# A change to a kernel

A Trainium2 kernel in raw Bass. Each change is traced through the code before it is run; then its result is given, and at the end why.

## The inputs

The reference program's inputs, by name, type and shape:

~~~text
x: float32 [1, 512, 512]
ctx_1024: float32 [1, 8192, 512]
itok_BxS_0_4095: int32 [1, 512]
itok_BxS2_1_4095: int32 [1, 8192]
L0_xattn_W_q: float32 [512, 512]
L0_xattn_b_q: float32 [512]
L0_xattn_W_kv: float32 [512, 1024]
L0_xattn_b_kv: float32 [1024]
L0_xattn_W_o: float32 [512, 512]
L0_xattn_b_o: float32 [512]
L0_attn_w_qkv: float32 [512, 1536]
L0_attn_w_o: float32 [512, 512]
L0_attn_log_scale: float32 [16]
L0_ffn_router_w: float32 [32, 512]
L0_ffn_router_bias: float32 [32]
L0_ffn_gate_w: float32 [32, 128, 512]
L0_ffn_up_w: float32 [32, 128, 512]
L0_ffn_down_w: float32 [32, 512, 128]
L0_ffn_sgate_w: float32 [512, 512]
L0_ffn_sup_w: float32 [512, 512]
L0_ffn_sdown_w: float32 [512, 512]
~~~

## The kernel

This version passes the check below. Parts that the changes do not touch are left out, as marked.

~~~python
# ... lines 1 to 3 stand in the diff
import concourse.bass as bass
from concourse import mybir
F32 = mybir.dt.float32
F32R = mybir.dt.float32r
I32 = mybir.dt.int32
ALU = mybir.AluOpType
ACT = mybir.ActivationFunctionType
AX = mybir.AxisListType.X
T = 512
D = 512
NKEY = 8192
NCH = 16
NE = 36
SCALE = 1.0 / math.sqrt(32.0)
EPS = 1e-5
MAGIC = 12582912.0
INV2PI = 0.15915494309189535
P2A = 6.28125
P2B = 0.0019353071795864769
HALF_PI = 1.5707963267948966
NEG = -1.0e30
class Engine:
    def __init__(self, e, sem):
        self.e, self.sem, self.n, self.seen = e, sem, 0, {}
    def wait(self, *marks):
        for m in marks:
            if m is None:
                continue
            if isinstance(m, list):
                self.wait(*m)
                continue
            sem, value = m
            if self.seen.get(id(sem), 0) < value:
                self.e.wait_ge(sem, value)
                self.seen[id(sem)] = value
    def sig(self, ins):
        self.n += 1
        ins.then_inc(self.sem, 1)
        return (self.sem, self.n)
    def last(self):
        return (self.sem, self.n) if self.n else None
# ... lines 45 to 52 left out
def build(nc, A, out):
    top = ExitStack()
    with top:
        def sem(name):
            return top.enter_context(nc.semaphore(name))
        PE = Engine(nc.tensor, sem("pe_done"))
        DV = Engine(nc.vector, sem("dve_done"))
        AC = Engine(nc.scalar, sem("act_done"))
        PL = Engine(nc.gpsimd, sem("pool_done"))
        SP = Engine(nc.sync, sem("sp_done"))
        lanes = []
        def lane(name):
            lanes.append(Lane(sem(name)))
# ... lines 66 to 71 left out
        def barrier(but=()):
            marks = [x.last() for x in (PE, DV, AC, PL)] + [(l.sem, l.n) for l in lanes if l.n and l not in but]
            for x in (PE, DV, AC, PL, SP):
                x.wait(marks)
        def split(src, hi, lo, ready, free=None, lo_engine=None):
            AC.wait(ready, free)
            m = AC.sig(nc.scalar.copy(hi, src))
            x = lo_engine or DV
            x.wait(ready, free, m)
            return x.sig(x.e.tensor_tensor(lo, src, hi.bitcast(F32), ALU.subtract))
        def mm3(o, lh, ll, rh, rl, nk, first=True, last=True, between=None):
            for k in range(nk):
                for i, (a_, b_) in enumerate(((lh, rh), (lh, rl), (ll, rh))):
                    ins = nc.tensor.matmul(o, a_(k), b_(k), start=first and k + i == 0,
                                           stop=last and k == nk - 1 and i == 2)
# ... lines 87 to 94 left out
        PS = top.enter_context(nc.psum_tensor("PS", [128, 8, 512], F32))
        base, sbp = stack()
        ident = sbp("ident", [128, 128])
        cst = sbp("cst", [128, 48])
        ones = sbp("ones", [128, 32])
        X = sbp("X", [128, 4, 512])
        st6 = sbp("st6", [128, 4, 6])
        mv = sbp("mv", [128, 4, 2])
        rstd = sbp("rstd", [128, 4])
        epst = sbp("epst", [128, 1])
        hpi = sbp("hpi", [128, 1])
# ... lines 106 to 111 left out
        t_const = l_c.dma(SP, ident[:, :], A["c_ident"])
        t_const = l_c.dma(SP, cst[:, :], A["cst"])
        t_ones = DV.sig(nc.vector.memset(ones[:, :], 1.0))
        DV.sig(nc.vector.memset(hpi[:, :], HALF_PI))
        t_eps = DV.sig(nc.vector.memset(epst[:, :], EPS))
        def warm(n, bank):
            for i in range(n):
                nc.tensor.matmul(PS[:, bank, 0:128], ident[:, :], ident[:, :], start=True, stop=True)
        def normalize(src, xn, t, ready):
            DV.wait(ready)
            m = DV.sig(nc.vector.bn_stats(st6[:, t, :], src[:, t, :]))
            DV.wait(m)
            m = DV.sig(nc.vector.bn_aggr(mv[:, t, :], st6[:, t, :]))
            AC.wait(m, t_eps)
            m = AC.sig(nc.scalar.activation(rstd[:, t:t + 1], mv[:, t, 1:2], ACT.Sqrt, bias=epst[:, 0:1]))
            DV.wait(m)
            m = DV.sig(nc.vector.reciprocal(rstd[:, t:t + 1], rstd[:, t:t + 1]))
            DV.wait(m)
            return DV.sig(nc.vector.tensor_scalar(xn[:, t, :], src[:, t, :], mv[:, t, 0:1], rstd[:, t:t + 1],
                                                  ALU.subtract, ALU.mult))
        def transpose_tile(xn, hT, lT, t, ready):
            PE.wait(ready, t_const)
            for c in range(4):
                ins = nc.tensor.transpose(PS[:, 4 + t, c * 128:(c + 1) * 128], xn[:, t, c * 128:(c + 1) * 128], ident[:, :])
            cols = slice(t * 128, (t + 1) * 128)
            return split(PS[:, 4 + t, :].rearrange("p (c n) -> p c n", c=4), hT[:, :, cols], lT[:, :, cols], PE.sig(ins))
        def transpose_split(blk, hT, lT, ready, free=None):
            PE.wait(ready, t_const, free)
            tr = []
            for c in range(4):
                for t in range(4):
                    ins = nc.tensor.transpose(PS[:, c, t * 128:(t + 1) * 128], blk(t, c), ident[:, :])
                tr.append(PE.sig(ins))
            done = []
            for c in range(4):
                done.append(split(PS[:, c, :], hT[:, c, :], lT[:, c, :], tr[c], free))
            return done
        cross, sbc = stack()
        nm = sbc("nm", [128, 16, 4])
        R = [sbc(f"R{i}", [128, 4, 512], F32R) for i in range(4)]
        cs2 = sbc("cs2", [128, 2, 4, 512])
        W0 = [sbc(f"W0{i}", [128, 4, 512]) for i in range(2)]
        o3 = sbc("o3", [128, 512])
# ... lines 155 to 159 left out
        kh = [x_[:, :, 0:512] for x_ in khd]
# ... lines 161 to 169 left out
        def write_parts(q, ln, parts, first=0):
            for i, p_ in enumerate(parts):
                m_ = ln.dma(q, qscr[first + i], p_[:, :, :])
            return m_
        def Qs(p_, ix, cols=slice(0, 512)):
            x_ = (Wh, Wl)[ix // 8]
            o_ = ix % 8 * 512
            return x_[p_, o_ // 1024, o_ % 1024 + cols.start:o_ % 1024 + cols.stop]
        s1b, sbx = stack()
        y = [sbx(f"y{i}", [128, 4, 512]) for i in range(1)]
        yh, yl = R[0:2], R[2:4]
        kr = [sbx(f"kr{i}", [128, 4, 512]) for i in range(2)]
        ks, vo = W0[0], [W0[1]]
        cs = [sbx(f"cs{i}", [128, 2, 512]) for i in range(2)]
        ang, nn = [cs2[:, i, :, :].rearrange("p a b -> p (a b)")[:, 0:1536] for i in range(2)]
        cosv = sbx("cosv", [128, 1536])
        sinv = sbx("sinv", [128, 1536])
        wq, wk, wv, xn, qsw = ks, vo[0], kr[1], qe, cs2[:, 0, :, :]
# ... lines 188 to 226 left out
        for part in (P2A, P2B):
# ... lines 228 to 248 left out
        def cosines():
            AC.wait(opening["abs"], t_eps)
# ... lines 251 to 258 left out
        def layer_norm():
            AC.wait(t_st, t_eps)
# ... lines 261 to 271 left out
        def query_input():
            PE.wait(opening["xn"])
            for t in range(4):
                for c in range(4):
                    ins = nc.tensor.transpose(PS[:, t, c * 128:(c + 1) * 128], xn[:, t, c * 128:(c + 1) * 128], ident[:, :])
                cols = slice(t * 128, (t + 1) * 128)
# ... lines 278 to 291 left out
        def rotate_query(g):
            z, x_ = qsw[:, g, :], qe[:, g, :]
# ... lines 294 to 316 left out
        halves = [(i + 16) % 32 for i in range(32)]
        maxfree, cycle, half = [None] * 3, [0], {}
        bank = [0, [None, None]]
# ... lines 320 to 326 left out
        def load_y(c):
            if c < NCH:
                SP.wait(yhm.get(c - 1), ylm.get(c - 1))
                yin[c] = load_input(c)
        def load_cs(c):
            if c < NCH:
                SP.wait(ropes.get((c - 2, 3)))
# ... lines 334 to 336 left out
        def y_high(c, k):
            AC.wait(yin[c], k_use.get(c - 2))
            yhm[c] = AC.sig(nc.scalar.copy(yh[c % 2][:, k, :], y[0][:, k, :]))
        def y_low(c):
            E = PL if c > 1 else DV
            E.wait(yin[c], k_use.get(c - 2), yhm[c])
# ... lines 343 to 345 left out
        def rope(c, g):
            x, z, ct = kr[c % 2][:, g, :], ks[:, g, :], cs[c % 2]
            DV.wait(kev[c][g], opening["wq"], ropes.get((c - 1, g)))
# ... lines 349 to 355 left out
            E.wait(ropes[c, g], max_last.get(c - 2))
# ... lines 357 to 359 left out
        def key_high(c, g):
            x_ = khd[c % 2]
            AC.wait(ropes[c, g], max_last.get(c - 2), kh_out.get(c - 2))
            khm[c, g] = AC.sig(nc.scalar.copy(x_[:, g, 0:512], kr[c % 2][:, g, :]))
        def key_low(c):
            PL.wait(PL.last(), khm[c, 3], kl_out.get(c - 1), k_use[-1])
# ... lines 366 to 371 left out
        def score_pairs(c, g, qp, which, left, right):
            for t in range(2):
                qt = 2 * qp + t
                for hd in range(4):
                    rows = slice(32 * hd, 32 * hd + 32)
# ... lines 377 to 385 left out
        def larger(c, g, qp, hp, i, b, *marks):
            DV.wait(*marks)
            for j in range(2):
                for t in range(2):
                    m = DV.sig(nc.vector.tensor_tensor_reduce(
                        out=rel[i][:, j, t, :], in0=PS[:, 2 * b + j, t * 256:(t + 1) * 256], in1=rel[i][:, j, t, :],
                        scale=1.0, scalar=NEG, op0=ALU.add, op1=ALU.max,
                        accum_out=mpart[:, 4 * (2 * hp + j) + g, 2 * qp + t, c:c + 1]))
# ... lines 394 to 428 left out
        def maxima_out(g):
            DV.wait(DV.last())
            t_nmg[g] = DV.sig(nc.vector.tensor_reduce(nm[:, g:16:4, :], mpart[:, g:16:4, :, :], AX, ALU.max, negate=True))
        def maxima_rows(g):
            b = 7 if g else 6
            PE.wait(t_nmg[g], bank[1][0], nm_free.get(g - 1))
# ... lines 435 to 445 left out
        def load_k(n):
            g, c, i = n // NCH, n % NCH, n % 3
            if n < NB:
                SP.wait(qk_use.get(n - 3))
# ... lines 450 to 452 left out
        def load_v(n):
            g, c, i = n // NCH, n % NCH, n % 3
            if n < NB:
                SP.wait(pv_use.get(n - 3))
                vin[n] = l_v[i].dma(SP, vt[i], vscr[g, c].rearrange("p (j n) -> p j n", j=4))
        def first_keys():
# ... lines 459 to 463 left out
            PL.wait(PL.last(), max_last[NCH - 2], kh_out[NCH - 2])
            t_k1.append(PL.sig(nc.gpsimd.memset(kp[0][96:97, :, :].bitcast(F32), 1.0)))
        def second_keys():
# ... lines 467 to 470 left out
            PL.wait(PL.last(), kl_out[NCH - 1])
# ... lines 472 to 516 left out
        for c, u in order:
            kev.setdefault(c, [])
            if True:
# ... lines 520 to 542 left out
                if u < 4:
                    AC.wait(kl_m.get(c - 2))
                    m = AC.sig(nc.scalar.activation(kr[c % 2][:, u, :], PS[:, 6 + b, :], ACT.Identity,
                                                    bias=cst[:, 12 + u:13 + u]))
                    kev[c].append(m)
                else:
                    AC.wait(v_out.get(c - 1))
# ... lines 550 to 563 left out
        PL.wait(PL.last(), max_last[NCH - 1], kh_out[NCH - 1])
        t_k1.append(PL.sig(nc.gpsimd.memset(kp[2][96:97, :, :].bitcast(F32), 1.0)))
# ... lines 566 to 570 left out
        acc = [W0, [sb2(f"acc1{i}", [128, 4, 512]) for i in range(2)]]
# ... lines 572 to 575 left out
        on = [sb2("on0", [128, 512]), o3]
        bo = sb2("bo", [128, 512])
        load_k(2)
        t_pos = l_a.dma(SP, n2[:, :], A["c_pos"].to_broadcast([128, 512]))
        t_wo = l_w.dma(SP, acc[1][0][:, :, :], A["wo_x"].rearrange("(k p) n -> p k n", p=128))
        def angle_steps():
            ts, tt = nc.gpsimd.tensor_scalar, nc.gpsimd.tensor_tensor
            yield lambda: ts(pr2[:, :], n2[:, :], cst[:, 2:3], None, ALU.mult)
            for g in range(4):
                a = cs2[:, 1, g, :]
                yield lambda: ts(a, pr2[:, :], ex[:, g:g + 1], None, ALU.mult)
                yield lambda: ts(n2[:, :], a, INV2PI, MAGIC, ALU.mult, ALU.add)
                yield lambda: ts(n2[:, :], n2[:, :], MAGIC, None, ALU.subtract)
                for part in (P2A, P2B):
                    yield lambda: ts(tm2[:, :], n2[:, :], part, None, ALU.mult)
                    yield lambda: tt(a, a, tm2[:, :], ALU.subtract)
                yield lambda: ts(a, a, 3.1415925, -3.1415925, ALU.min, ALU.max)
        PL.wait(t_pos, t_ex)
        steps = angle_steps()
        def angle_step(after):
            for step in itertools.islice(steps, 1):
                PL.wait(PL.last(), after)
                PL.sig(step())
# ... lines 599 to 609 left out
        def denominators(g):
            PE.wait(accm[64 * g + 62], accm[64 * g + 61])
            for i in range(2):
                for hd in range(4):
                    ins = nc.tensor.matmul(PS[32 * hd:32 * hd + 32, 7, :], ones[:, :], acc[g % 2][i][:, hd, :],
                                           start=False, stop=i == 1)
            accfree[g % 2] = final[g] = PE.sig(ins)
        def outputs(g):
            DV.wait(final[g])
            m_ = DV.sig(nc.vector.reciprocal(rec[:, :], DEN))
# ... lines 620 to 622 left out
            m_ = DV.sig(nc.vector.tensor_tensor(o[:, :], o[:, :], rec[:, :], ALU.mult))
            t_ots[g] = m_
            return free
        def output_parts(g):
            o = on[g % 2]
            AC.wait(t_ots[g])
            h_ = AC.sig(nc.scalar.activation(R[0][:, g, :], o[:, :], ACT.Identity, bias=cst[:, 16 + g:17 + g]))
            DV.wait(h_)
            t_ots[g] = DV.sig(nc.vector.scalar_tensor_tensor(R[1][:, g, :], o[:, :], cst[:, 16 + g:17 + g],
                                                             R[0][:, g, :].bitcast(F32), ALU.add, ALU.subtract))
        t_ots = {}
        onm = {}
        def scores(p):
            s, pr = p // 2, p % 2
            n, j = s // 4, s % 4
            g = s // 64
            b = p % 3
            PE.wait(kin[n], t_k1[n % 3], spfree[b], t_qst[g], t_qmx[g])
            for i in range(2):
                hd = 2 * pr + i
                ins = nc.tensor.matmul(PS[:, 2 * b + i, :], kp[n % 3][0:97, hd, j * 128:(j + 1) * 128],
                                       Qs(slice(0, 97), 4 * hd + g), start=True, stop=True)
            m = PE.sig(ins)
            if j == 3:
                qk_use[n] = m
            AC.wait(m, Pfree.get(s - 4), accm.get(s - 4))
            expm[s, pr] = spfree[b] = AC.sig(nc.scalar.activation(
                P[s % 4][:, 2 * pr:2 * pr + 2, :], PS[:, 2 * b:2 * b + 2, :], ACT.Exp, scale=SCALE))
        def add_up(s):
# ... lines 652 to 658 left out
            if nth < 2:
                DV.wait(accfree[g % 2], t_wos if g == 1 else None)
                accm[s] = DV.sig(nc.vector.tensor_copy(a[:, :, :], P[s % 4][:, :, :]))
            else:
                DV.wait(accm[before])
                accm[s] = DV.sig(nc.vector.tensor_tensor(a[:, :, :], a[:, :, :], P[s % 4][:, :, :], ALU.add))
        def values(z):
            n, j = z // 4, z % 4
            g, kt = z // 64, z % 64
            PE.wait(vin[n], expm[z, 0], expm[z, 1])
            if kt == 0:
                PE.wait(onm.get(g - 1))
            for hd in range(4):
                ins = nc.tensor.matmul(PS[32 * hd:32 * hd + 32, 6, :], vt[n % 3][:, j, 32 * hd:32 * hd + 32],
                                       P[z % 4][:, hd, :], start=kt == 0, stop=kt == 63)
            if kt == 63:
                m = PE.sig(ins)
                AC.wait(m)
                AC.wait(t_ots.get(g - 2))
                onm[g] = AC.sig(nc.scalar.copy(on[g % 2][:, :], O))
            if on_pe(kt):
                if kt == 7:
                    PE.wait(dfree)
                for hd in range(4):
                    ins = nc.tensor.matmul(PS[32 * hd:32 * hd + 32, 7, :], ones[:, :], P[z % 4][:, hd, :],
                                           start=kt == 7, stop=False)
            Pfree[z] = pv_use[n] = PE.sig(ins)
            if j == 3:
                load_k(n + 3)
                load_v(n + 3)
                if n < 3:
                    load_queries(n + 1)
                    load_rows(n + 1)
        queue, turn = [], 0
        t_bo = l_c.dma(SP, bo[:, :], A["b_o"].to_broadcast([128, 512]))
        l_qw = lane("l_qw")
        qw = {}
        def after_step(s_):
            if 128 <= s_ < 144 and s_ % 4 == 1:
                PL.wait(t_bo, expm[s_, 1])
                PL.sig(nc.gpsimd.tensor_tensor(X[:, s_ % 16 // 4, :], X[:, s_ % 16 // 4, :], bo[:, :], ALU.add))
            if s_ == 200:
                SP.wait(accfree[0])
                for i in range(2):
                    qw["in"] = l_qw.dma(SP, W0[i][:, :, :],
                                        A["w_qkv"].rearrange("(k p) n -> p k n", p=128)[:, :, i * 512:(i + 1) * 512])
            if s_ == 232:
                AC.wait(PL.last())
                t_abs.append(AC.sig(nc.scalar.activation(cs2[:, 0, :, :], cs2[:, 1, :, :], ACT.Abs)))
        t_abs = []
        for p in range(2 * total):
            scores(p)
            if p % 2:
                add_up(p // 2)
                queue.append(p // 2)
                if p // 2 % 5 == 4 and p // 2 > 20:
                    angle_step(expm[p // 2, 1])
                if p // 2 in (2, 3, 4):
                    maxima_rows(p // 2 - 1)
                after_step(p // 2)
                if p // 2 == 8:
                    t_wos = split(acc[1][0][:, :, :], R[2][:, :, :], R[3][:, :, :], t_wo, None, PL)
            if p % 3 < 2:
                continue
            turn += 1
            for _ in range(1 + (turn % 2 == 0)):
                if len(queue) > 2:
                    z = queue.pop(0)
                    values(z)
                    if z >= 64 and z % 64 == 1:
                        denominators(z // 64 - 1)
                    if z >= 64 and z % 64 == 2:
                        dfree = outputs(z // 64 - 1)
                    if z >= 64 and z % 64 == 6:
# ... lines 733 to 743 stand in the diff
        s2.close()
        two.close()
        me, sbe = stack()
        W = [sbe(f"We{i}", [128, 1536]) for i in range(3)]
        l_e = [lane(f"l_e{i}") for i in range(3)]
        rw = sbe("rw", [128, 4, 32])
        rwh = sbe("rwh", [128, 4, 32], F32R)
        rwl = sbe("rwl", [128, 4, 32], F32R)
        rb = sbe("rb", [128, 32])
        sq, sbq = stack()
# ... lines 754 to 769 stand in the diff
        t_vw = lane("l_vw").dma(SP, at_[:, :, :], wqkv[:, :, 1024:1536])
        l_m = lane("l_m")
        t_mask = l_m.dma(SP, mask[:, :], A["c_mask"])
        l_r = lane("l_router")
        l_r.dma(SP, rw[:, :, :], A["router_w"].rearrange("(k p) n -> p k n", p=128))
        t_rw = l_r.dma(SP, rb[:, :], A["router_b"].to_broadcast([128, 32]))
        wh, wl = ws[0] + [R[2]], ws[1] + [R[3]]
        def out_products(qt, o, ks_, first, last):
            for k in ks_:
                for i, (a_, b_) in enumerate(((0, 2), (0, 3), (1, 2))):
# ... lines 780 to 814 stand in the diff
        t_o3 = DV.sig(nc.vector.scalar_tensor_tensor(R[1][:, 3, :], o3[:, :], cst[:, 19:20], R[0][:, 3, :].bitcast(F32),
                                                     ALU.add, ALU.subtract))
        for qt in range(4):
            out_products(qt, PS[:, qt, :], (0, 1, 2), True, False)
        PE.wait(a, t_o3)
        t_out1 = [PE.sig(out_products(qt, PS[:, qt, :], (3,), False, True)) for qt in range(4)]
        def low_parts(part, src, hi_mark):
            for k in range(4):
                PL.wait(hi_mark)
                m_ = PL.sig(nc.gpsimd.tensor_tensor(wl[part][:, k, :], src[:, k, :], wh[part][:, k, :].bitcast(F32),
                                                    ALU.subtract))
            return m_
# ... lines 827 to 833 stand in the diff
        t_vws = low_parts(2, at_, m_vw)
        t_wsplit = [t_qws, t_kws, t_vws]
        SP.wait(t_qws)
        t_wo = lane("l_o").dma(SP, W0[0][:, :, :], A["w_o"].rearrange("(k p) n -> p k n", p=128))
        for e in range(3):
# ... lines 839 to 1021 stand in the diff
        xh3, xl3 = R[0], R[1]
        lgT = sbm("lgT", [32, 512])
        lg = sbm("lg", [128, 4, 32])
        sc = sbm("sc", [128, 4, 32])
        m8 = sbm("m8", [128, 4, 8])
        col = sbm("col", [128, 4, 4])
        rp = sbm("rp", [128, 4, 32])
        wT = sbm("wT", [NE, 512])
        Eh = [sbm(f"Eh{i}", [128, 1536], F32R) for i in range(4)]
        El = [sbm(f"El{i}", [128, 1536], F32R) for i in range(4)]
        wb = [sbm(f"wb{i}", [128, 512]) for i in range(3)]
        sg = [sbm(f"sg{i}", [128, 512]) for i in range(2)]
        hf_ = [sbm(f"hf{i}", [128, 512]) for i in range(2)]
        hh = [sbm(f"hh{i}", [128, 512], F32R) for i in range(2)]
        hl_ = [sbm(f"hl{i}", [128, 512], F32R) for i in range(2)]
        l_wb = [lane(f"l_wb{i}") for i in range(3)]
        win, wbin, es, dn, hm, sgm, um = {}, {}, {}, {}, {}, {}, {}
        def load_e(e):
            if e >= NE:
                return
            SP.wait(es.get(e - 3))
            win[e] = l_e[e % 3].dma(SP, W[e % 3][:, :], A["w_e"][e])
        def load_wb(e):
            if e >= NE:
                return
            SP.wait(hm.get(e - 3))
            wbin[e] = l_wb[e % 3].dma(SP, wb[e % 3][:, :], wscr[e:e + 1, :].to_broadcast([128, 512]))
        def split_e(e):
            if e < NE:
                es[e] = split(W[e % 3][:, :], Eh[e % 4][:, :], El[e % 4][:, :], win[e], dn.get(e - 4), PL)
        for e in range(3):
            win[e] = (l_e[e].sem, l_e[e].n)
        t_wT0 = PL.sig(nc.gpsimd.memset(wT[:, :], 1.0))
        PE.wait(t_rws, t_xT)
        m = PE.sig(mm3(PS[0:32, 0, :], lambda k: rwh[:, k, :], lambda k: rwl[:, k, :],
# ... lines 1057 to 1059 left out
        m = AC.sig(nc.scalar.copy(lgT[:, :], PS[0:32, 0, :]))
        split_e(1)
        PE.wait(m)
        for t in range(4):
            ins = nc.tensor.transpose(PS[:, 1, t * 32:(t + 1) * 32], lgT[:, t * 128:(t + 1) * 128], ident[0:32, 0:32])
        m = PE.sig(ins)
        DV.wait(m)
        for t in range(4):
            m = DV.sig(nc.vector.tensor_tensor(lg[:, t, :], PS[:, 1, t * 32:(t + 1) * 32], rb[:, :], ALU.add))
        DV.wait(m)
        m = DV.sig(nc.vector.tensor_reduce(col[:, :, 0], lg[:, :, :], AX, ALU.max, negate=True))
        AC.wait(m)
        for t in range(4):
            m = AC.sig(nc.scalar.activation(sc[:, t, :], lg[:, t, :], ACT.Exp, bias=col[:, t, 0:1],
                                            accum_out=col[:, t, 1:2]))
        DV.wait(m)
        m = DV.sig(nc.vector.reciprocal(col[:, :, 2], col[:, :, 1]))
        DV.wait(m)
        for t in range(4):
            m = DV.sig(nc.vector.tensor_scalar(sc[:, t, :], sc[:, t, :], col[:, t, 2:3], None, ALU.mult))
# ... lines 1080 to 1083 left out
        m = DV.sig(nc.vector.tensor_reduce(col[:, :, 3], m8[:, :, 0:4], AX, ALU.add))
# ... lines 1085 to 1087 left out
        m = DV.sig(nc.vector.reciprocal(col[:, :, 1], col[:, :, 3]))
# ... lines 1089 to 1095 left out
        m = DV.sig(nc.vector.tensor_tensor(rp[:, :, :], rp[:, :, :], sc[:, :, :], ALU.mult))
        DV.wait(m)
        for t in range(4):
            m = DV.sig(nc.vector.tensor_scalar(rp[:, t, :], rp[:, t, :], col[:, t, 1:2], None, ALU.mult))
        t_rp = m
        def weights_out():
            PE.wait(t_rp)
            for t in range(4):
                ins = nc.tensor.transpose(PS[0:32, 0, t * 128:(t + 1) * 128], rp[:, t, :], ident[:, :])
            m = PE.sig(ins)
            AC.wait(m, t_wT0)
            m = AC.sig(nc.scalar.copy(wT[0:32, :], PS[0:32, 0, :]))
# ... lines 1108 to 1110 left out
        PE.wait(t_xT)
        def weigh(e):
            x = hf_[e % 2][:, :]
            DV.wait(um[e], wbin[e])
            m_ = DV.sig(nc.vector.tensor_tensor(x, x, wb[e % 3][:, :], ALU.mult))
            hm[e] = split(x, hh[e % 2][:, :], hl_[e % 2][:, :], m_, dn.get(e - 2))
        for e in range(NE + 2):
            if e < NE:
# ... lines 1119 to 1123 left out
                for i in range(2):
                    PE.wait(um.get(e - 2))
# ... lines 1126 to 1129 left out
                    marks.append(PE.sig(ins))
# ... lines 1131 to 1135 left out
                AC.wait(marks[0], hm.get(e - 2))
                sgm[e] = AC.sig(nc.scalar.activation(sg[e % 2][:, :], G, ACT.Silu))
                DV.wait(sgm[e], marks[1], hm.get(e - 2))
                um[e] = DV.sig(nc.vector.tensor_tensor(hf_[e % 2][:, :], sg[e % 2][:, :], U, ALU.mult))
# ... lines 1140 to 1143 left out
            if e >= 2:
# ... lines 1145 to 1147 left out
                for t in range(4):
                    ins = mm3(PS[:, t, :], lambda k: hh[z % 2][:, t * 128:(t + 1) * 128],
                              lambda k: hl_[z % 2][:, t * 128:(t + 1) * 128], lambda k: H, lambda k: L, 1,
                              first=z == 0, last=z == NE - 1)
                dn[z] = PE.sig(ins)
        DV.wait(dn[NE - 1])
        for t in range(4):
            m = DV.sig(nc.vector.tensor_tensor(X[:, t, :], X[:, t, :], PS[:, t, :], ALU.add))
        SP.wait(m)
        l_out = lane("l_out")
        t_out = l_out.dma(SP, out.rearrange("o (t p) d -> p (o t) d", p=128), X[:, :, :])
        SP.wait([(l.sem, l.n) for l in lanes if l.n])
# ... lines 1160 to 1164 left out
def kernel(**inputs):
    import numpy as np
    import concourse.bacc as _bacc
    from concourse import mybir as _mybir
    from concourse.bass_utils import run_bass_kernel_spmd as _run
    I = {k: np.asarray(v) for k, v in inputs.items()}
# ... lines 1171 to 1183 left out
    cols = np.concatenate([perm, 512 + perm, 1024 + np.arange(512)])
    ar["w_qkv"] = np.ascontiguousarray(I["L0_attn_w_qkv"][:, cols])
# ... lines 1186 to 1192 left out
    cst = np.zeros((128, 48), f)
    cst[:, 0] = invf[p % 16]
    cst[:, 2] = inv2[p % 16]
    cst[:, 3] = invf[p % 16]
    cst[:, 20] = np.where(p % 32 < 16, -1.0, 1.0)
    for g in range(4):
        cst[:, 4 + g] = I["L0_attn_log_scale"][4 * g + p // 32]
        cst[:, 8 + g] = I["L0_xattn_b_q"][perm_x[128 * g + p]]
        cst[:, 12 + g] = I["L0_xattn_b_kv"][perm_x[128 * g + p]]
# ... lines 1202 to 1224 left out
    for name, a in ar.items():
        a = np.ascontiguousarray(a)
        feed["in_" + name] = a
        A[name] = nc.dram_tensor("in_" + name, a.shape, _mybir.dt.from_np(a.dtype), kind="ExternalInput").ap()
# ... lines 1229 to 1232 left out
~~~

## The check

Each version is built for the chip and then run in the instruction-level simulator with its race detector on. The run must end, and the outputs must be finite and agree with the reference within bounds. A version can fail by a data race, a semaphore race, a deadlock, NaN or inf, wrong values, a read of memory that it has not written, or a refusal by the build. The simulator fills memory that was never written with NaN and refuses most reads of bytes that still belong to an earlier tile.

## Change 1, to the kernel above

~~~diff
--- before.py
+++ after.py
@@ -1,3 +1,5 @@
+import collections
+import functools
 import itertools
 import math
 from contextlib import ExitStack
@@ -733,11 +735,6 @@
                         output_parts(z // 64 - 1)
         for z in queue:
             values(z)
-        AC.wait(PL.last(), t_eps)
-        m = t_abs[0]
-        t_sin = AC.sig(nc.scalar.activation(cs2[:, 1, :, :], cs2[:, 1, :, :], ACT.Sin, scale=cst[:, 20:21]))
-        AC.wait(m)
-        t_cs2 = AC.sig(nc.scalar.activation(cs2[:, 0, :, :], cs2[:, 0, :, :], ACT.Sin, scale=-1.0, bias=hpi[:, 0:1]))
         denominators(3)
         PE.wait(expm[total - 1, 0], expm[total - 1, 1])
         barrier()
@@ -754,16 +751,16 @@
         V2 = sbq("V2", [128, 4, 512])
         xn2 = V2
         qk = [sbq(f"qk{i}", [128, 4, 512]) for i in range(2)]
-        QKh = [sbq(f"QKh{i}", [128, 4, 512], F32R) for i in range(2)]
         swp = [sbq(f"swp{i}", [128, 512]) for i in range(2)]
         idr = sbq("idr", [128, 128], F32R)
-        onr = sbq("onr", [128, 128], F32R)
         mask = sbq("mask", [128, 256])
-        mkr = sbq("mkr", [128, 256], F32R)
-        mxz = [sbq(f"mxz{i}", [128, 4, 128]) for i in range(2)]
-        nmz = [sbq(f"nmz{i}", [128, 512], F32R) for i in range(2)]
-        Pt = [sbq(f"Pt{i}", [128, 4, 512]) for i in range(2)]
-        dn_ = [sbq(f"dn{i}", [128, 512]) for i in range(2)]
+        mkr = sbq("mkr", [128, 128], F32R)
+        nmx = sbq("nmx", [128, 64])
+        den = sbq("den", [128, 64])
+        recx = sbq("recx", [128, 512])
+        rt = [sbq(f"rt{i}", [128, 512]) for i in range(2)]
+        P2 = [sbq(f"P2{i}", [128, 4, 512]) for i in range(2)]
+        PT = [sbq(f"PT{j}", [128, 4, 512 - 128 * j]) for j in range(4)]
         at_ = sbq("at", [128, 4, 512])
         ws = [[sbq(f"w{p_}{x_}", [128, 4, 512], F32R) for p_ in "qk"] for x_ in "hl"]
         wqkv = A["w_qkv"].rearrange("(k p) n -> p k n", p=128)
@@ -780,35 +777,34 @@
                     ins = nc.tensor.matmul(o, R[a_][:, k, qt * 128:(qt + 1) * 128], R[b_][:, k, :],
                                            start=first and k == ks_[0] and i == 0, stop=last and k == ks_[-1] and i == 2)
             return ins
-        def norm_tiles(o, ready, xn, hT, lT, fill):
-            done = []
-            for p_ in range(2):
-                for qt in (2 * p_, 2 * p_ + 1):
-                    DV.wait(ready[qt])
-                    m_ = DV.sig(nc.vector.tensor_tensor(X[:, qt, :], X[:, qt, :], o[qt], ALU.add))
-                    DV.wait(m_)
-                    m_ = DV.sig(nc.vector.bn_stats(st6[:, qt, :], X[:, qt, :]))
-                    DV.wait(m_)
-                    m_ = DV.sig(nc.vector.bn_aggr(mv[:, qt, :], st6[:, qt, :]))
-                r_ = rstd[:, 2 * p_:2 * p_ + 2]
-                AC.wait(m_, t_eps)
-                m_ = AC.sig(nc.scalar.activation(r_, mv[:, 2 * p_:2 * p_ + 2, 1], ACT.Sqrt, bias=epst[:, 0:1]))
+        def norm_tiles(o, ready, xn, hT, lT, spare):
+            for qt in range(4):
+                DV.wait(ready[qt])
+                m_ = DV.sig(nc.vector.tensor_tensor(X[:, qt, :], X[:, qt, :], o[qt], ALU.add))
                 DV.wait(m_)
-                m_ = DV.sig(nc.vector.reciprocal(r_, r_))
+                m_ = DV.sig(nc.vector.bn_stats(st6[:, qt, :], X[:, qt, :]))
                 DV.wait(m_)
-                for qt in (2 * p_, 2 * p_ + 1):
-                    m_ = DV.sig(nc.vector.tensor_scalar(xn[:, qt, :], X[:, qt, :], mv[:, qt, 0:1], rstd[:, qt:qt + 1],
-                                                        ALU.subtract, ALU.mult))
-                    fill(qt)
-                    done.append(transpose_tile(xn, hT, lT, qt, m_))
-            return done
+                m_ = DV.sig(nc.vector.bn_aggr(mv[:, qt, :], st6[:, qt, :]))
+            AC.wait(m_, t_eps)
+            m_ = AC.sig(nc.scalar.activation(rstd[:, :], mv[:, :, 1], ACT.Sqrt, bias=epst[:, 0:1]))
+            DV.wait(m_)
+            m_ = DV.sig(nc.vector.reciprocal(rstd[:, :], rstd[:, :]))
+            DV.wait(m_)
+            scaled = [DV.sig(nc.vector.tensor_scalar(xn[:, qt, :], X[:, qt, :], mv[:, qt, 0:1], rstd[:, qt:qt + 1],
+                                                     ALU.subtract, ALU.mult)) for qt in range(4)]
+            for _ in range(18):
+                nc.tensor.matmul(PS[:, spare, :], hT[:, 0, 0:128], hT[:, 0, :], start=True, stop=True)
+            return [transpose_tile(xn, hT, lT, qt, scaled[qt]) for qt in range(4)]
+        AC.wait(t_abs, PL.last(), t_eps)
+        t_sin = AC.sig(nc.scalar.activation(cs2[:, 1, :, :], cs2[:, 1, :, :], ACT.Sin, scale=cst[:, 20:21]))
+        t_cs2 = AC.sig(nc.scalar.activation(cs2[:, 0, :, :], cs2[:, 0, :, :], ACT.Sin, scale=-1.0, bias=hpi[:, 0:1]))
         m = DV.sig(nc.vector.reciprocal(rec3[:, :], DEN))
         DV.wait(m)
         m = DV.sig(nc.vector.tensor_tensor(o3[:, :], o3[:, :], rec3[:, :], ALU.mult))
+        AC.wait(m)
+        a = AC.sig(nc.scalar.activation(R[0][:, 3, :], o3[:, :], ACT.Identity, bias=cst[:, 19:20]))
         AC.wait(qw["in"])
         m_qw = AC.sig(nc.scalar.copy(wh[0][:, :, :], W0[0][:, :, :]))
-        AC.wait(m)
-        a = AC.sig(nc.scalar.activation(R[0][:, 3, :], o3[:, :], ACT.Identity, bias=cst[:, 19:20]))
         m_kw = AC.sig(nc.scalar.copy(wh[1][:, :, :], W0[1][:, :, :]))
         AC.sig(nc.scalar.activation(dmy[:, 0:1], epst[:, 0:1], ACT.Sqrt))
         DV.wait(a)
@@ -827,7 +823,7 @@
         DV.wait(m_qw)
         t_qws = DV.sig(nc.vector.tensor_tensor(wl[0][:, :, :], W0[0][:, :, :], wh[0][:, :, :].bitcast(F32), ALU.subtract))
         t_kws = low_parts(1, W0[1], m_kw)
-        t_xT = norm_tiles([PS[:, qt, :] for qt in range(4)], t_out1, xn2, R[0], R[1], lambda t: warm(5, 4 + t))
+        t_xT = norm_tiles([PS[:, qt, :] for qt in range(4)], t_out1, xn2, R[0], R[1], 4)
         AC.wait(t_vw, t_out1)
         m_vw = AC.sig(nc.scalar.copy(wh[2][:, :, :], at_[:, :, :]))
         PL.wait(t_out1)
@@ -839,183 +835,161 @@
             l_e[e].dma(SP, W[e][:, :], A["w_e"][e])
         AC.wait(t_const)
         AC.sig(nc.scalar.copy(idr[:, :], ident[:, :]))
-        AC.sig(nc.scalar.activation(onr[:, :], ident[:, :], ACT.Identity, scale=0.0, bias=1.0))
         AC.wait(t_mask)
-        t_mkr = AC.sig(nc.scalar.copy(mkr[:, :], mask[:, :]))
-        for i in range(2):
-            t_mxz = PL.sig(nc.gpsimd.memset(mxz[i][:, :, :], 0.0))
+        t_mkr = AC.sig(nc.scalar.copy(mkr[:, :], mask[:, 0:128]))
         rows = [slice(32 * hd, 32 * hd + 32) for hd in range(4)]
-        evq, rot, hi, evv, kdone = {}, {}, {}, {}, {}
-        pbank, nproj = [t_out1[0], t_out1[1]], [0]
+        evq, rot, kdone = {}, {}, {}
+        free2, turn2 = [t_out1[0], t_out1[1]], [0]
+        def next_bank():
+            turn2[0] += 1
+            PE.wait(free2[turn2[0] % 2])
+            return turn2[0] % 2
+        def projection(part, u):
+            PE.wait(t_wsplit[part], t_xT)
+            b = next_bank()
+            cols = slice(u * 128, (u + 1) * 128)
+            for n in range(12):
+                k, i = n // 3, n % 3
+                if part < 2:
+                    l_, r_ = ((wh, 0), (wh, 1), (wl, 0))[i]
+                    ins = nc.tensor.matmul(PS[:, b, :], l_[part][:, k, cols], R[r_][:, k, :], start=n == 0, stop=n == 11)
+                else:
+                    l_, r_ = ((0, wh), (0, wl), (1, wh))[i]
+                    ins = nc.tensor.matmul(PS[:, b, :], R[l_][:, k, cols], r_[2][:, k, :], start=n == 0, stop=n == 11)
+            kdone[part, u] = m_ = PE.sig(ins)
+            AC.wait(m_)
+            if part == 0:
+                ins = nc.scalar.mul(qk[0][:, u, :], PS[:, b, :], SCALE)
+            else:
+                ins = nc.scalar.copy((qk[1] if part == 1 else V2)[:, u, :], PS[:, b, :])
+            free2[b] = evq[part, u] = AC.sig(ins)
         def rotate(part, g):
             x, z = qk[part][:, g, :], swp[part][:, :]
             DV.wait(evq[part, g], rot.get((part, g - 1)), t_sin, t_cs2)
-            a_ = DV.sig(nc.vector.stream_shuffle(z, x, halves))
-            DV.wait(a_)
+            m_ = DV.sig(nc.vector.stream_shuffle(z, x, halves))
+            DV.wait(m_)
             a_ = DV.sig(nc.vector.tensor_tensor(x, x, cs2[:, 0, g, :], ALU.mult))
             b_ = DV.sig(nc.vector.tensor_tensor(z, z, cs2[:, 1, g, :], ALU.mult))
             DV.wait(a_, b_)
             rot[part, g] = DV.sig(nc.vector.tensor_tensor(x, x, z, ALU.add))
-        def high(part, g):
-            AC.wait(rot[part, g])
-            hi[part, g] = AC.sig(nc.scalar.copy(QKh[part][:, g, :], qk[part][:, g, :]))
-        def projection(part, u):
-            b = nproj[0] % 2
-            nproj[0] += 1
-            o = PS[:, b, :]
-            for n in range(12):
-                k, i = n // 3, n % 3
-                if n == 0:
-                    PE.wait(pbank[b], t_wsplit[part], t_xT)
-                cols = slice(u * 128, (u + 1) * 128)
-                if part < 2:
-                    l_, r_ = ((wh, 0), (wh, 1), (wl, 0))[i]
-                    ins = nc.tensor.matmul(o, l_[part][:, k, cols], R[r_][:, k, :], start=n == 0, stop=n == 11)
-                else:
-                    l_, r_ = ((0, wh), (0, wl), (1, wh))[i]
-                    ins = nc.tensor.matmul(o, R[l_][:, k, cols], r_[2][:, k, :], start=n == 0, stop=n == 11)
-                if n < 11:
-                    yield
-            kdone[part, u] = m_ = PE.sig(ins)
-            AC.wait(m_)
-            if part == 0:
-                ins = nc.scalar.mul(qk[0][:, u, :], o, SCALE)
-            else:
-                ins = nc.scalar.copy((qk[1] if part == 1 else V2)[:, u, :], o)
-            pbank[b] = evq[part, u] = AC.sig(ins)
-            if part < 2:
-                rotate(part, u)
-            yield
-        ring = [1, 2]
-        pairfree = {0: None, 1: None, 2: None}
-        mred, t_nmt, t_nmz, st_use = {}, {}, {}, {}
-        def take_pair():
-            ring.append(ring.pop(0))
-            return ring[-1]
-        def row_maxima(g, qt, hp):
-            b = take_pair()
-            w = 128 * (qt + 1)
-            PE.wait(hi[0, g], hi[1, g], pairfree[b], t_mkr)
-            for hd in (2 * hp, 2 * hp + 1):
-                nc.tensor.matmul(PS[:, 2 * b + hd % 2, 0:w], QKh[0][rows[hd], g, qt * 128:(qt + 1) * 128],
-                                 QKh[1][rows[hd], g, 0:w], start=True, stop=False)
-            for hd in (2 * hp, 2 * hp + 1):
-                ins = nc.tensor.matmul(PS[:, 2 * b + hd % 2, w - 128:w], idr[:, :], mkr[:, 0:128], start=False, stop=True)
-            DV.wait(PE.sig(ins), t_nmt.get(g - 2), t_mxz)
-            pairfree[b] = mred[g] = DV.sig(nc.vector.tensor_reduce(
-                mxz[g % 2][:, qt, 64 * hp:64 * hp + 64:32], PS[:, 2 * b:2 * b + 2, 0:w], AX, ALU.max, negate=True))
-        def shifts(g):
-            b = take_pair()
-            PE.wait(mred[g], pairfree[b])
+        tiles = (((3, 0),), ((2, 0),), ((1, 0), (0, 256)))
+        scored, maxed, raised, turned = {}, {}, {}, {}
+        pt_in, pv_done, t_at, t_as = {}, {}, {}, {}
+        def scores(u):
+            g = u // 3
+            PE.wait(rot[0, g], rot[1, g], t_mkr, raised.get(u - 1))
+            for qt, off in tiles[u % 3]:
+                w = 128 * (qt + 1)
+                for hd in range(4):
+                    nc.tensor.matmul(PS[:, 2 + hd, off:off + w], qk[0][rows[hd], g, qt * 128:(qt + 1) * 128],
+                                     qk[1][rows[hd], g, 0:w], start=True, stop=False)
+                for hd in range(4):
+                    ins = nc.tensor.matmul(PS[:, 2 + hd, off + w - 128:off + w], idr[:, :], mkr[:, :],
+                                           start=False, stop=True)
+                    if hd % 2:
+                        scored[u, qt, hd // 2] = PE.sig(ins)
+        def maxima(u):
+            for qt, off in tiles[u % 3]:
+                w = 128 * (qt + 1)
+                for hp in range(2):
+                    DV.wait(scored[u, qt, hp])
+                    c = 16 * (u // 3) + 4 * qt + 2 * hp
+                    maxed[u, qt, hp] = DV.sig(nc.vector.tensor_reduce(
+                        nmx[:, c:c + 2], PS[:, 2 + 2 * hp:4 + 2 * hp, off:off + w], AX, ALU.max, negate=True))
+        def exponentials(u):
+            AC.wait(turned.get(u - 2))
+            for qt, off in tiles[u % 3]:
+                w = 128 * (qt + 1)
+                for hd in range(4):
+                    c = 16 * (u // 3) + 4 * qt + hd
+                    AC.wait(maxed[u, qt, hd // 2])
+                    raised[u] = AC.sig(nc.scalar.activation(
+                        P2[u % 2][:, hd, off:off + w], PS[:, 2 + hd, off:off + w], ACT.Exp,
+                        bias=nmx[:, c:c + 1], accum_out=den[:, c:c + 1]))
+        def turn_over(u):
+            g, n = u // 3, 0
+            PE.wait(raised[u])
+            for qt, off in tiles[u % 3]:
+                for j in range(qt + 1):
+                    b = next_bank()
+                    for hd in range(4):
+                        ins = nc.tensor.transpose(PS[:, b, 128 * hd:128 * hd + 128],
+                                                  P2[u % 2][:, hd, off + 128 * j:off + 128 * j + 128], ident[:, :])
+                    turned[u] = m_ = PE.sig(ins)
+                    out = PT[j][:, :, 128 * (qt - j):128 * (qt - j) + 128]
+                    src = PS[:, b, :].rearrange("p (h n) -> p h n", h=4)
+                    if n < 2 - u % 3 or n == 0:
+                        AC.wait(m_, pv_done.get(g - 1))
+                        free2[b] = AC.sig(nc.scalar.copy(out, src))
+                    else:
+                        DV.wait(m_, pv_done.get(g - 1))
+                        free2[b] = DV.sig(nc.vector.tensor_copy(out, src))
+                    pt_in.setdefault(g, []).append(free2[b])
+                    n += 1
+        def values(g):
+            PE.wait(pt_in[g], t_at.get(g - 1), [evq[2, j] for j in range(4)])
+            for j in range(4):
+                for hd in range(4):
+                    ins = nc.tensor.matmul(PS[rows[hd], 7, 128 * j:512], V2[:, j, 128 * g + 32 * hd:128 * g + 32 * hd + 32],
+                                           PT[j][:, hd, :], start=j == 0, stop=j == 3)
+            pv_done[g] = PE.sig(ins)
+        def weighted(g):
+            c = slice(16 * g, 16 * g + 16)
+            x_ = recx[:, :]
+            DV.wait(raised[3 * g + 2])
+            m_ = DV.sig(nc.vector.reciprocal(den[:, c], den[:, c]))
+            DV.wait(m_, rx_done.get(g - 1))
+            m_ = DV.sig(nc.vector.tensor_copy(x_.rearrange("p (h o) -> p h o", o=32),
+                                              den[:, c].rearrange("p (h o) -> p h o", o=1).to_broadcast([128, 16, 32])))
+            PE.wait(m_)
+            b = next_bank()
             for qt in range(4):
-                ins = nc.tensor.transpose(PS[:, 2 * b, qt * 128:(qt + 1) * 128], mxz[g % 2][:, qt, :], ident[:, :])
-            t_nmt[g] = PE.sig(ins)
-            AC.wait(t_nmt[g], st_use.get(g - 2))
-            pairfree[b] = t_nmz[g] = AC.sig(nc.scalar.copy(nmz[g % 2][:, :], PS[:, 2 * b, :]))
-        pfree, ex2 = {}, {}
-        def scores(g, j, hp):
-            n, b = 4 * g + j, take_pair()
-            w = 512 - 128 * j
-            PE.wait(t_nmz[g], pairfree[b])
-            heads = (2 * hp, 2 * hp + 1)
-            o = [PS[:, 2 * b + i, 0:w] for i in range(2)]
-            for i, hd in enumerate(heads):
-                nc.tensor.matmul(o[i], qk[1][rows[hd], g, j * 128:(j + 1) * 128], qk[0][rows[hd], g, 128 * j:512],
-                                 start=True, stop=False)
-            for i, hd in enumerate(heads):
-                nc.tensor.matmul(o[i], onr[rows[hd], :], nmz[g % 2][rows[hd], 128 * j:512], start=False, stop=False)
-            for i in range(2):
-                ins = nc.tensor.matmul(o[i][:, 0:128], idr[:, :], mkr[:, 128:256], start=False, stop=True)
-            st_use[g] = m_ = PE.sig(ins)
-            AC.wait(m_, pfree.get(n - 2))
-            pairfree[b] = ex2[n, hp] = AC.sig(nc.scalar.activation(
-                Pt[n % 2][:, 2 * hp:2 * hp + 2, 0:w], PS[:, 2 * b:2 * b + 2, 0:w], ACT.Exp))
-        t_at, oc_free = {}, {}
-        def values(g, j):
-            n = 4 * g + j
-            w = 512 - 128 * j
-            PE.wait(ex2[n, 0], ex2[n, 1], oc_free.get(g - 1), evq[2, j])
-            for hd in range(4):
-                nc.tensor.matmul(PS[rows[hd], 6, 128 * j:512], V2[:, j, 128 * g + 32 * hd:128 * g + 32 * hd + 32],
-                                 Pt[n % 2][:, hd, 0:w], start=j == 0, stop=j == 3)
-            for hd in range(4):
-                ins = nc.tensor.matmul(PS[rows[hd], 7, 128 * j:512], ones[:, :], Pt[n % 2][:, hd, 0:w],
-                                       start=j == 0, stop=j == 3)
-            pfree[n] = m_ = PE.sig(ins)
-            if j == 3:
-                AC.wait(m_, t_at.get(g - 2), t_vws)
-                AC.sig(nc.scalar.copy(at_[:, g, :], PS[:, 6, :]))
-                oc_free[g] = AC.sig(nc.scalar.copy(dn_[g % 2][:, :], PS[:, 7, :]))
-        def weighted(g):
-            DV.wait(oc_free[g])
-            m_ = DV.sig(nc.vector.reciprocal(dn_[g % 2][:, :], dn_[g % 2][:, :]))
-            DV.wait(m_)
-            t_at[g] = DV.sig(nc.vector.tensor_tensor(at_[:, g, :], at_[:, g, :], dn_[g % 2][:, :], ALU.mult))
-        t_as = {}
+                ins = nc.tensor.transpose(PS[:, b, qt * 128:(qt + 1) * 128], x_[:, qt * 128:(qt + 1) * 128], ident[:, :])
+            rx_done[g] = m_ = PE.sig(ins)
+            AC.wait(m_, t_at.get(g - 2))
+            free2[b] = m_ = AC.sig(nc.scalar.copy(rt[g % 2][:, :], PS[:, b, :]))
+            DV.wait(m_, pv_done[g], t_vws)
+            t_at[g] = DV.sig(nc.vector.tensor_tensor(at_[:, g, :], PS[:, 7, :], rt[g % 2][:, :], ALU.mult))
+        rx_done = {}
         def attention_parts(g):
-            t_as[g] = split(at_[:, g, :], R[0][:, g, :], R[1][:, g, :], t_at[g], [kdone[2, 3], kdone[0, 3], kdone[1, 3]])
-        def run(steps, n=None):
-            for _ in itertools.islice(steps, n):
-                pass
-        for u in range(2):
-            run(projection(0, u))
-        for u in range(2):
-            run(projection(1, u))
-            high(0, u)
-        high(1, 0)
-        fill = itertools.chain.from_iterable(projection(2, u) for u in range(4))
-        run(fill, 24)
-        high(1, 1)
-        for qt in (3, 2, 1, 0):
-            for hp in range(2):
-                row_maxima(0, qt, hp)
-                run(fill, 3)
-        run(fill)
-        maxima_order = [(qt, hp) for qt in (3, 2, 1, 0) for hp in range(2)]
+            t_as[g] = split(at_[:, g, :], R[0][:, g, :], R[1][:, g, :], t_at[g], kdone[2, 3])
+        def finish(u):
+            turn_over(u)
+            if u % 3 == 2:
+                values(u // 3)
+                weighted(u // 3)
+                if u // 3:
+                    attention_parts(u // 3 - 1)
         for g in range(4):
-            fill = itertools.chain.from_iterable(projection(p_, g + 2) for p_ in range(2) if g < 2)
-            run(fill, 6)
-            shifts(g)
-            run(fill, 3)
-            mx = list(maxima_order) if g < 3 else []
-            sc_ = [(j, hp) for j in range(4) for hp in range(2)]
-            if g == 2:
-                ring.append(0)
-                pairfree[0] = pbank
-            ready = 0
-            for i, (j, hp) in enumerate(sc_):
-                scores(g, j, hp)
-                if mx:
-                    row_maxima(g + 1, *mx.pop(0))
-                run(fill, 2)
-                if i % 2 and j:
-                    values(g, j - 1)
-            run(fill)
-            values(g, 3)
-            if g < 2:
-                high(0, g + 2)
-                high(1, g + 2)
-            weighted(g)
-            if g == 1:
-                for g_ in range(2):
-                    attention_parts(g_)
-            if g == 0:
+            for part in range(2):
+                projection(part, g)
+                rotate(part, g)
+        t_wos = []
+        for u in range(12):
+            scores(u)
+            if u < 4:
+                projection(2, u)
+            maxima(u)
+            if u:
+                finish(u - 1)
+            exponentials(u)
+            if 3 < u < 8:
+                k = u - 4
                 AC.wait(t_wo, kdone[2, 3])
-                m_ = AC.sig(nc.scalar.copy(R[2][:, :, :], W0[0][:, :, :]))
-                PL.wait(kdone[2, 3])
-                t_wos = low_parts(2, W0[0], m_)
-            if g == 2:
-                attention_parts(2)
-                t_rws = split(rw[:, :, :], rwh[:, :, :], rwl[:, :, :], t_rw)
+                m_ = AC.sig(nc.scalar.copy(R[2][:, k, :], W0[0][:, k, :]))
+                PL.wait(m_)
+                t_wos.append(PL.sig(nc.gpsimd.tensor_tensor(R[3][:, k, :], W0[0][:, k, :], R[2][:, k, :].bitcast(F32),
+                                                            ALU.subtract)))
         AC.sig(nc.scalar.activation(dmy[:, 1:2], epst[:, 0:1], ACT.Sqrt))
+        finish(11)
         attention_parts(3)
-        PE.wait([t_as[g_] for g_ in range(3)], t_wos, [pairfree[b] for b in range(3)])
+        PE.wait([t_as[g_] for g_ in range(3)], t_wos, raised[11])
         for qt in range(4):
-            out_products(qt, PS[:, qt, :], (0, 1, 2), True, False)
+            out_products(qt, PS[:, 2 + qt, :], (0, 1, 2), True, False)
         PE.wait(t_as[3])
-        t_out2 = [PE.sig(out_products(qt, PS[:, qt, :], (3,), False, True)) for qt in range(4)]
-        PE.wait(oc_free[3])
-        t_xT = norm_tiles([PS[:, qt, :] for qt in range(4)], t_out2, xn2, R[0], R[1], lambda t: warm(5, 4 + t))
+        t_out2 = [PE.sig(out_products(qt, PS[:, 2 + qt, :], (3,), False, True)) for qt in range(4)]
+        t_rws = split(rw[:, :, :], rwh[:, :, :], rwl[:, :, :], t_rw)
+        t_xT = norm_tiles([PS[:, 2 + qt, :] for qt in range(4)], t_out2, xn2, R[0], R[1], 0)
         barrier(l_e)
         sq.close()
         mo, sbm = stack()
~~~

### Trace

1. The hunks in order.
- Imports: `collections` and `functools` are added.
- End of the previous stage: the two `ACT.Sin` calls on `cs2` leave the place before `barrier()`.
- Buffers: `QKh`, `onr`, `mxz`, `nmz`, `Pt`, `dn_` go. `nmx`, `den`, `recx`, `rt`, `P2`, `PT` come, and `mkr` shrinks to 128 columns.
- `norm_tiles`: one square root for four tiles, then 18 filler matmuls into bank `spare`, then transposes into banks 4 to 7.
- The `Sin` calls return after the barrier, and the activation into `R[0][:, 3, :]` moves ahead of the weight copies.
- First `norm_tiles` call: `spare` is 4.
- Attention: projections and transposes share banks 0 and 1 through `next_bank`, scores use banks 2 to 5, values use bank 7. Twelve units run. The output product uses banks 2 to 5, and the second `norm_tiles` call has spare 0.

2. Does the space still fit? Bytes per partition removed: QKh 16384, onr 512, half of mkr 512, mxz 4096, nmz 4096, Pt 16384, dn_ 4096, total 46080. Added: nmx 256, den 256, recx 2048, rt 4096, P2 16384, PT 16*(512+384+256+128) = 20480, total 43520. The stack shrinks, so this closes.

3. Are the moved `Sin` calls ordered? `AC.wait(t_abs, PL.last(), t_eps)` accepts the list `t_abs`, filled at `s_ == 232`. The first call overwrites `cs2[:, 1]` after the earlier `Abs` read it, and the second overwrites `cs2[:, 0]`. `rotate` waits `t_sin, t_cs2`. Closed.

4. `norm_tiles`, first call. Four adds read banks 0 to 3 after `ready[qt]`. The filler matmuls read `R[0][:, 0, :]`, already read by `out_products`, and write bank 4, whose earlier users ended at `barrier()`. The splits write `R[0]` only after `PE.sig(ins)` of later transposes, and TensorE matmuls complete in program order. Closed.

5. `norm_tiles`, second call. The adds read banks 2 to 5 and the transposes write banks 4 to 7. `transpose_tile` waits `scaled[qt]`, a VectorE mark above all four adds, so banks 4 and 5 are free. Bank 0 gets filler with no wait of its own. Its last readers are copies of `turn_over(11)` and the `rt` copy. The former are in `pt_in[3]`, waited in `values(3)`; the latter precedes `t_at[3]` and `t_as[3]`, waited by `PE.wait(t_as[3])`. Closed.

6. Projections. `free2` starts as `t_out1[0], t_out1[1]`, and `PE.wait(t_wsplit[part], t_xT)` covers the adds reading banks 0 and 1. Each later use waits for the copy stored in `free2[b]`. `V2` is `xn2`, overwritten after `kdone[2, u]`, which follows the transposes that read it. Closed.

7. Units by hand.
- u=0: tile (3,0), w=512, banks 2 to 5 at columns 0 to 511.
- u=1: tile (2,0), w=384.
- u=2: tiles (1,0) with w=256 and (0,256) with w=128, both in banks 2 to 5.
- u=11 is like u=2 with g=3.

`scores(u)` waits `raised.get(u - 1)`, so a unit never overwrites unread scores of the one before. `exponentials(u)` waits `turned.get(u - 2)` for `P2[u % 2]`. At u=3, `projection(2, 3)` is issued before `finish(2)`, so `evq[2, 3]` exists for `values(0)`.

8. Do the engines wait in a circle? PE at u=3 waits raised[2], issued on ScalarE at u=2 after `finish(1)`, whose copies wait only transposes already issued. `weighted(0)` waits raised[2], its transposes wait the copy, and its multiply waits `pv_done[0]`, issued earlier. No cycle appears.

9. Layout of `PT` and the denominators. For qt=2, j=1 the copy goes to `PT[1][:, :, 128:256]`, matching queries 256 to 383 in `PS[rows[hd], 7, 128:512]`. j=0 covers all 512 columns with start, and j=1 to 3 accumulate on written columns. `recx` column 32*(4*qt+hd)+o transposes to partition 32*hd+o at column 128*qt+query, as bank 7 has it. `den` is written by `accum_out` before raised[3g+2]. Values are right.

10. Reuse of `R` and `at_`. `R[0][:, g]` is overwritten after `kdone[2, 3]`, the last projection. `R[2]` waits `t_wo, kdone[2, 3]`, and `R[3]` follows through `PL.wait(m_)`. `at_` waits `t_vws`. Closed.

11. Is bank sharing within unit u=2 ordered? For tile (1,0), PE issues four score matmuls, then masks, with `if hd % 2: scored[u, qt, hd // 2] = PE.sig(ins)`. The mark scored[2,1,0] fires once the masks of banks 2 and 3 end. VectorE may then run the reduction over `PS[:, 2 + 2 * hp:4 + 2 * hp, off:off + w]`, banks 2 and 3, columns 0 to 255.

12. PE meanwhile masks banks 4 and 5 and goes to tile (0,256), where `nc.tensor.matmul(PS[:, 2 + hd, off:off + w], ...)` writes bank 2, columns 256 to 383. The only PE wait in `scores` is at the top, on `rot[0, g]`, `rot[1, g]`, `t_mkr` and `raised.get(u - 1)`. Nothing makes PE wait for maxed[2,1,0]. The columns are disjoint, but the Trainium skill's PSUM page says that a TensorE write and a VectorE read of one bank and quadrant at once raise `PSUM_COLLISION`, disjoint columns included.

13. Can timing keep them apart? The reduction spans 512 elements at one per cycle, over 500 ns. Between scored[2,1,0] and the next write of bank 2 PE has only two 128-column masks. If VectorE is ready, the accesses overlap. If it is late, the reduction may fall after the writes, but no wait ensures that.

14. A second pair exists. `exponentials(2)` waits maxed[2,1,0] for hd=0 and reads bank 2, columns 0 to 255, while VectorE may still be reducing banks 2 and 3 at columns 256 to 383 for qt=0. No wait orders ScalarE after maxed[2,0,0] there. Two engines reading one bank at once also collide by that page. `finish(1)` puts copies between on ScalarE, which may hide it in time.

15. Does start=True of tile (0,256) harm tile (1,0)? It clears written bits of bank 2, not data, and the qt=1 group has stopped. Values survive; the fault is the bank access alone.

16. Other banks: in units with one tile each reduction follows the last write to its pair, and each exponential follows the reduction of its pair. Bank 7 waits `t_at.get(g - 1)`. Only units 2, 5, 8 and 11 are exposed.

17. Weighing: space, values, layout, progress and buffer reuse hold. The unordered bank access in unit 2 between the qt=0 score matmul and the qt=1 reduction is the first fault, with the ScalarE and VectorE reads second. The bytes do not overlap, so a checker comparing only bytes would let it through; the check counts bank conflicts as races. The forecast is a data race by PSUM bank conflict, with real doubt over how it is detected.

Verdict before the run: it fails with a data race (chance of passing: 42 in 100).

### Result

The version failed with a data race.

~~~text
PsumBankConflict: PSUM bank conflict (core 0): DVE READ(PS) and the earlier PE WRITE(PS) both use PSUM bank 2, partitions 0-31, and nothing orders them: the earlier instruction is PE instruction #6144 and engine DVE is only synchronized with PE instructions through #6141.
Prior Instruction I-14153 :  PE Matmult out=[dt.float32@PS_set+1280:[[4096, 128], [1, 128]]] in=[dt.float32@qk1_set:[[2048, 32], [1, 128]], dt.float32@qk0_set:[[2048, 32], [1, 128]]] start_tensor_calc=True stop_tensor_calc=False tile_size=(32, 128) tile_position=(0, 0) 
Current Instruction I-14177 : DVE TensorReduce wait:S[pe_done]>=1202 out=[dt.float32@nmx_set+4:[[64, 128], [1, 2]]] in=[dt.float32@PS_set+1024:[[4096, 128], [512, 2], [1, 256]]] op=AluOpType.max axis=AxisListType.X negate=True  update:S[dve_done]++1
~~~

## Trying a fix

Step 12 found this: offset 1280 is bank 2, column 256, written by PE #6144; the reduction starting at 1024 waits only through #6141. Both maxima must wait for the pair's last mask. Step 14's ScalarE read must likewise wait for the pair's last reduction.

~~~diff
--- before.py
+++ after.py
@@ -893,5 +893,5 @@
                 w = 128 * (qt + 1)
                 for hp in range(2):
-                    DV.wait(scored[u, qt, hp])
+                    DV.wait(scored[u, tiles[u % 3][-1][0], hp])
                     c = 16 * (u // 3) + 4 * qt + 2 * hp
                     maxed[u, qt, hp] = DV.sig(nc.vector.tensor_reduce(
@@ -903,5 +903,5 @@
                 for hd in range(4):
                     c = 16 * (u // 3) + 4 * qt + hd
-                    AC.wait(maxed[u, qt, hd // 2])
+                    AC.wait(maxed[u, tiles[u % 3][-1][0], hd // 2])
                     raised[u] = AC.sig(nc.scalar.activation(
                         P2[u % 2][:, hd, off:off + w], PS[:, 2 + hd, off:off + w], ACT.Exp,
~~~

After the last tile's mark for a bank pair, PE writes only the other pair until raised[u], so both reductions of that pair are clear of PE. ScalarE then starts after VectorE has left the pair. Every awaited mark is already issued, so no cycle appears, and no space or count changes. The clearing of written bits by the second tile leaves the data. The remaining risk is a later fault, hidden because the run stopped at unit 2. Chance of passing: 85 in 100.

The patched version passed the check.

The run confirms that the conflict is gone; it was not run on a chip. The patch cures the fault. It gives up overlapping a first-tile reduction with the second tile's writes to the same bank pair; the second tile's masks of banks 4 and 5 may still run beside the reduction of banks 2 and 3. `ScalarE` now also waits through `maxed[u, 1, 1]`, since `maxima` loops over tiles outside pairs. The `AC.wait` hunk was not tested alone. "PE writes only the other pair until raised[u]" is false: `projection(2, u)` and `turn_over(u - 1)` write banks 0 and 1. Those banks are in neither pair, so the ordering argument stands.

## Why change 1 failed

The rule is in the message and in the Trainium skill's PSUM page: two engines may not use one bank and quadrant together, even at disjoint columns. Before the change each unit of row maxima took its own bank pair, guarded by `pairfree[b]`, and its single reduction followed the pair's last mask. On a chip the page's collision makes reads mostly return wrong data, so the maxima could come out wrong when the accesses overlap (not run).

The trace in hindsight. The forecast was right, and by the true cause. Steps 11 and 12 decided it, and both hold. The space totals of step 2 recount to 46080 and 43520 bytes, and the 512-element reduction of step 13 takes about 533 ns at 0.96 GHz. Step 17's doubt over detection is settled: the checker works by bank and quadrant. Step 14's second pair, ScalarE and VectorE both reading bank 2, was not reported, because the run stopped at the first conflict. The printed code gives no order for it, so it stands as read from the code, not shown by a run. The patched version closes it with the `AC.wait` on the last tile's `maxed` mark of the pair. One detail of step 14 is wrong: `finish(1)` puts one copy on ScalarE, not several, since `n < 2 - u % 3 or n == 0` holds only for n=0 there and the other two go to VectorE.

To carry over. When a change packs a second tile into other columns of a PSUM bank, check that waits order each reader against every access by another engine to that bank in the same quadrant: either the reader waits for that access, or that access waits for the reader. A wait for the write that finished the reader's own columns is not enough when more writes to the bank follow.
